# First raw-Bass version of an eight-head graph attention layer with residual, ELU and layer norm: projection and score setup, then a hardware loop over row blocks and heads with a fused normalisation tail

A Trainium2 kernel in raw Bass, reviewed for correctness before it was run.

## The reference

~~~python
import numpy as np
import jax
import jax.numpy as jnp
def _softmax(x, axis=-1):
    return jax.nn.softmax(x, axis=axis)
def _gelu(x):
    return jax.nn.gelu(x, approximate=True)
def _silu(x):
    return jax.nn.silu(x)
def _sigmoid(x):
    return jax.nn.sigmoid(x)
def _layernorm(x, axis=-1, eps=1e-5):
    m = jnp.mean(x, axis=axis, keepdims=True)
    v = jnp.var(x, axis=axis, keepdims=True)
    return (x - m) / jnp.sqrt(v + eps)
def _scatter_add(tgt, idx, src, axis=0):
    return tgt.at[idx].add(src)
def _segment_sum(src, seg, n):
    return jax.ops.segment_sum(src, seg, n)
kernel_name = 'mk_adj_resnorm_d1_adj_512_1c831e'
def setup_inputs(seed: int = 0):
    np.random.seed(seed)
    _w = jnp.asarray
    def _rec_inputs():
        import jax
        import jax.numpy as jnp
        _gk = jax.random.key(seed)
        x = -0.0005963 + 1.001 * jax.random.normal(jax.random.fold_in(_gk, 1), (6144, 512), jnp.float32)
        _a = jax.random.bernoulli(jax.random.fold_in(_gk, 2), 0.00520833, (6144, 6144))
        _a = jnp.logical_or(_a, jnp.swapaxes(_a, -1, -2))
        _a = jnp.logical_or(_a, jnp.eye(6144, dtype=bool))
        adj = _a.astype(jnp.int32)
        return x, adj
    x, adj = _rec_inputs()
    def _L0_gnn_setup():
        import jax, jax.numpy as jnp
        import numpy as np
        N = 6144
        IN_FEATS = 512
        OUT_FEATS = 64
        NHEADS = 8
        ALPHA = 0.2
        NEG_BIG = -9000000000000000.0
        key = jax.random.key(seed)
        k_x, k_adj, k_w, k_a1, k_a2 = jax.random.split(key, 5)
        x = jax.random.normal(k_x, (N, IN_FEATS), dtype=jnp.float32)
        adj = jax.random.randint(k_adj, (N, N), 0, 2, dtype=jnp.int32)
        gain = 1.414
        bw = gain * np.sqrt(6.0 / (IN_FEATS + OUT_FEATS))
        W = jax.random.uniform(k_w, (NHEADS, IN_FEATS, OUT_FEATS), jnp.float32, -bw, bw)
        ba = gain * np.sqrt(6.0 / (OUT_FEATS + 1))
        a1 = jax.random.uniform(k_a1, (NHEADS, OUT_FEATS), jnp.float32, -ba, ba)
        a2 = jax.random.uniform(k_a2, (NHEADS, OUT_FEATS), jnp.float32, -ba, ba)
        return {'x': x, 'adj': adj, 'W': W, 'a1': a1, 'a2': a2}
    _L0_gnn_all = _L0_gnn_setup()
    _L0_gnn_in = {k: v for k, v in _L0_gnn_all.items() if k in ('W', 'a1', 'a2', )}
    del _L0_gnn_all
    return {
        "x": x,
        "adj": adj,
        "L0_gnn_W": _L0_gnn_in["W"],
        "L0_gnn_a1": _L0_gnn_in["a1"],
        "L0_gnn_a2": _L0_gnn_in["a2"],
    }
def reference(x, adj, L0_gnn_W, L0_gnn_a1, L0_gnn_a2):
    import jax
    import jax.numpy as jnp
    def _L0_gnn_ref(x, adj, W, a1, a2):
        import jax, jax.numpy as jnp
        import numpy as np
        N = 6144
        IN_FEATS = 512
        OUT_FEATS = 64
        NHEADS = 8
        ALPHA = 0.2
        NEG_BIG = -9000000000000000.0
        h = jnp.einsum('ni,hif->hnf', x, W)
        s1 = jnp.einsum('hnf,hf->hn', h, a1)
        s2 = jnp.einsum('hnf,hf->hn', h, a2)
        scores = jax.nn.leaky_relu(s1[:, :, None] + s2[:, None, :], negative_slope=ALPHA)
        scores = jnp.where(adj[None] > 0, scores, NEG_BIG)
        att = jax.nn.softmax(scores, axis=-1)
        out = jnp.einsum('hnm,hmf->hnf', att, h)
        out = jnp.transpose(out, (1, 0, 2)).reshape(N, NHEADS * OUT_FEATS)
        return jax.nn.elu(out)
    x = _layernorm(x + _L0_gnn_ref(x, adj, L0_gnn_W, L0_gnn_a1, L0_gnn_a2), axis=-1)
    return x
_drawn_inputs = setup_inputs
def setup_inputs(seed=0):
    import zlib
    import numpy as np
    out = dict(_drawn_inputs(seed))
    spreads = {}
    factors = {}
    for name, (base, spread) in spreads.items():
        noise = np.random.default_rng([zlib.crc32(name.encode()), seed]).standard_normal(out[name].shape)
        drawn = base * np.exp(spread * noise) if base else spread * noise
        out[name] = jnp.asarray(drawn.astype(out[name].dtype))
    for name, factor in factors.items():
        out[name] = (out[name] * factor).astype(out[name].dtype)
    return out
~~~

## The kernel

A first version; none has passed the check yet.

The first block projects x through all heads in fp32, folds a1 and a2 into the weights to get both score vectors, and stores h and the score rows in DRAM scratch. The second block loops over 48 row blocks and 8 heads. It builds masked leaky-ReLU scores on VectorE, takes the exponential with its row sum on ScalarE, transposes the weights through TensorE and accumulates them against h. Each row block ends with ELU, the residual add and a layer norm whose reciprocal standard deviation comes from a power on GpSimd. Explicit semaphores order every engine, and `adj_row` and `e_t` each serve twice to save SBUF.

~~~python
def build(nc, x, x_t, adj, adj_t, w, a1, a2, out):
    from contextlib import ExitStack
    import concourse.bass as bass
    from concourse import mybir
    f32, f16, i32 = mybir.dt.float32, mybir.dt.float16, mybir.dt.int32
    ALU = mybir.AluOpType
    ACT = mybir.ActivationFunctionType
    AX = mybir.AxisListType
    RMAX = bass.bass_isa.ReduceOp.max
    ds = bass.ds
    P = 128
    N, D = x.shape
    H = a1.shape[0]
    F = a1.shape[1]
    KT = D // P
    MT = N // P
    CHUNK = 512
    CHUNKS = N // CHUNK
    TPC = CHUNK // P
    SLOPE = 0.2
    NEG_BIG = 9.0e15
    EPS = 1e-5
    h_dram = nc.dram_tensor("h_scratch", [MT, P, D], f32, kind="Internal").ap()
    s_rows_dram = nc.dram_tensor("s_rows_scratch", [2 * H, N], f32, kind="Internal").ap()
    keep = ExitStack()
    with keep:
        def sem(name):
            return keep.enter_context(nc.semaphore(name))
        s_col = keep.enter_context(nc.sbuf_tensor("s_col", [P, MT, 2 * H], f32))
        ident = keep.enter_context(nc.sbuf_tensor("ident", [P, P], f32))
        with ExitStack() as ph:
            def sb(name, shape, dt):
                return ph.enter_context(nc.sbuf_tensor(name, shape, dt))
            w_sb = sb("w_sb", [P, KT, D], f32)
            a_b = sb("a_b", [P, 2, D], f32)
            wa_prod = sb("wa_prod", [P, 2, D], f32)
            wa = sb("wa", [P, KT, 2 * H], f32)
            xt_sb = sb("xt_sb", [P, KT, N], f32)
            h_sb = sb("h_sb", [P, 2, D], f32)
            s_t = sb("s_t", [2 * H, N], f32)
            ps_s = ph.enter_context(nc.psum_tensor("ps_s", [P, 1024], f32))
            ps_t = ph.enter_context(nc.psum_tensor("ps_t", [P, 2, CHUNK], f32))
            ps_h = ph.enter_context(nc.psum_tensor("ps_h", [P, 4, D], f32))
            w_loaded, a_loaded, x_loaded = sem("w_loaded"), sem("a_loaded"), [sem(f"x_loaded{c}") for c in range(CHUNKS)]
            id_zero, id_ready = sem("id_zero"), sem("id_ready")
            wa_prod_done, wa_ready = sem("wa_prod_done"), sem("wa_ready")
            s_done, s_col_ready = sem("s_done"), sem("s_col_ready")
            st_done, st_ready = sem("st_done"), sem("st_ready")
            h_done, h_copied, h_stored, rows_stored = sem("h_done"), sem("h_copied"), sem("h_stored"), sem("rows_stored")
            block = ph.enter_context(nc.Block())
            @block.sync
            def _(sp):
                sp.dma_start(w_sb[:], w.rearrange("(t p) c -> p t c", p=P)).then_inc(w_loaded, 16)
                for a, src in enumerate((a1, a2)):
                    flat = src.rearrange("h f -> (h f)")[None, :]
                    sp.dma_start(a_b[:, a, :], flat.broadcast_to([P, D])).then_inc(a_loaded, 16)
                for c in range(CHUNKS):
                    part = x_t[:, c * CHUNK:(c + 1) * CHUNK].rearrange("(t p) n -> p t n", p=P)
                    sp.dma_start(xt_sb[:, :, c * CHUNK:(c + 1) * CHUNK], part).then_inc(x_loaded[c], 16)
                sp.wait_ge(st_ready, CHUNKS)
                sp.dma_start(s_rows_dram, s_t[:]).then_inc(rows_stored, 16)
                for m in range(MT):
                    sp.wait_ge(h_copied, m + 1)
                    sp.dma_start(h_dram[m], h_sb[:, m % 2, :]).then_inc(h_stored, 16)
                sp.wait_ge(h_stored, 16 * MT)
                sp.wait_ge(rows_stored, 16)
            @block.gpsimd
            def _(pool):
                nc.gpsimd.memset(ident[:], 0.0).then_inc(id_zero, 1)
                pool.wait_ge(id_zero, 1)
                nc.gpsimd.affine_select(out=ident[:], in_=ident[:], compare_op=ALU.not_equal, fill=1.0, base=0,
                                        pattern=[[-1, P]], channel_multiplier=1).then_inc(id_ready, 1)
            @block.vector
            def _(dve):
                dve.wait_ge(w_loaded, 16)
                dve.wait_ge(a_loaded, 32)
                for n in range(2 * KT):
                    a, k = n % 2, n // 2
                    if n >= 2:
                        dve.wait_ge(wa_ready, n - 1)
                    nc.vector.tensor_tensor(wa_prod[:, n % 2, :], w_sb[:, k, :], a_b[:, a, :],
                                            ALU.mult).then_inc(wa_prod_done, 1)
                    dve.wait_ge(wa_prod_done, n + 1)
                    nc.vector.tensor_reduce(wa[:, k, a * H:(a + 1) * H],
                                            wa_prod[:, n % 2, :].rearrange("p (h f) -> p h f", f=F),
                                            axis=AX.X, op=ALU.add).then_inc(wa_ready, 1)
                dve.wait_ge(s_done, MT)
                nc.vector.tensor_copy(s_col[:].rearrange("p m s -> p (m s)"),
                                      ps_s[:, 0:MT * 2 * H]).then_inc(s_col_ready, 1)
            @block.tensor
            def _(pe):
                pe.wait_ge(wa_ready, 2 * KT)
                for m in range(MT):
                    if m % TPC == 0:
                        pe.wait_ge(x_loaded[m // TPC], 16)
                    for k in range(KT):
                        last = nc.tensor.matmul(ps_s[:, m * 2 * H:(m + 1) * 2 * H], xt_sb[:, k, m * P:(m + 1) * P],
                                                wa[:, k, :], start=k == 0, stop=k == KT - 1)
                    last.then_inc(s_done, 1)
                pe.wait_ge(id_ready, 1)
                pe.wait_ge(s_col_ready, 1)
                for c in range(CHUNKS):
                    if c >= 2:
                        pe.wait_ge(st_ready, c - 1)
                    for t in range(TPC):
                        last = nc.tensor.transpose(ps_t[0:2 * H, c % 2, t * P:(t + 1) * P],
                                                   s_col[:, c * TPC + t, :], ident[:])
                    last.then_inc(st_done, 1)
                for m in range(MT):
                    if m >= 4:
                        pe.wait_ge(h_copied, m - 3)
                    for k in range(KT):
                        last = nc.tensor.matmul(ps_h[:, m % 4, :], xt_sb[:, k, m * P:(m + 1) * P], w_sb[:, k, :],
                                                start=k == 0, stop=k == KT - 1)
                    last.then_inc(h_done, 1)
            @block.scalar
            def _(act):
                for c in range(CHUNKS):
                    act.wait_ge(st_done, c + 1)
                    nc.scalar.copy(s_t[:, c * CHUNK:(c + 1) * CHUNK], ps_t[0:2 * H, c % 2, :]).then_inc(st_ready, 1)
                for m in range(MT):
                    act.wait_ge(h_done, m + 1)
                    if m >= 2:
                        act.wait_ge(h_stored, 16 * (m - 1))
                    nc.scalar.copy(h_sb[:, m % 2, :], ps_h[:, m % 4, :]).then_inc(h_copied, 1)
        with ExitStack() as ph:
            def sb(name, shape, dt):
                return ph.enter_context(nc.sbuf_tensor(name, shape, dt))
            adj_row = sb("adj_row", [P, N], i32)
            mask = sb("mask", [P, N], f32)
            s2_b = sb("s2_b", [P, N], f32)
            score = sb("score", [P, N], f32)
            e_t = sb("e_t", [P, MT, P], f32)
            h_head = sb("h_head", [P, MT, F], f32)
            x_row = sb("x_row", [P, D], f32)
            att = sb("att", [P, D], f32)
            elu_n = sb("elu_n", [P, D], f32)
            y_row = sb("y_row", [P, D], f32)
            neg_max = sb("neg_max", [P, 1], f32)
            den = sb("den", [P, 1], f32)
            rden = sb("rden", [P, 1], f32)
            stats = sb("stats", [P, 6], f32)
            mv = sb("mv", [P, 2], f32)
            rstd = sb("rstd", [P, 1], f32)
            expo = sb("expo", [P, 1], f32)
            neg_off = adj_row[:].bitcast(f32)
            scaled = e_t[:].rearrange("p m n -> p (m n)")
            ps_e = ph.enter_context(nc.psum_tensor("ps_e", [P, 2, 4 * P], f32))
            ps_o = ph.enter_context(nc.psum_tensor("ps_o", [P, 512], f32))
            TG = MT // 4
            g_adj, g_x, g_s2, g_h = sem("g_adj"), sem("g_x"), sem("g_s2"), sem("g_h")
            g_mask, g_off = sem("g_mask"), sem("g_off")
            g_dve, g_exp, g_tr, g_trc, g_pv = sem("g_dve"), sem("g_exp"), sem("g_tr"), sem("g_trc"), sem("g_pv")
            g_att, g_tail, g_elu, g_pow, g_y, g_out = sem("g_att"), sem("g_tail"), sem("g_elu"), sem("g_pow"), sem("g_y"), sem("g_out")
            g_ex = sem("g_ex")
            block = ph.enter_context(nc.Block())
            STEPS = 5
            TAIL = 5
            @block.sync
            def _(sp):
                with sp.Fori(0, MT) as i:
                    with sp.If(i > 0):
                        sp.wait_ge(g_exp, i * H)
                        sp.wait_ge(g_y, i)
                    sp.dma_start(adj_row[:], adj[ds(i * P, P), :]).then_inc(g_adj, 16)
                    sp.dma_start(x_row[:], x[ds(i * P, P), :]).then_inc(g_x, 16)
                    with sp.Fori(0, H) as h:
                        with sp.If(i * H + h > 0):
                            sp.wait_ge(g_exp, i * H + h)
                            sp.wait_ge(g_pv, i * H + h)
                        sp.dma_start(s2_b[:], s_rows_dram[ds(h + H, 1), :].broadcast_to([P, N])).then_inc(g_s2, 16)
                        sp.dma_start(h_head[:], h_dram.rearrange("m p (h f) -> h p m f", f=F)[ds(h, 1)]
                                     .rearrange("a p m f -> (a p) m f")).then_inc(g_h, 16)
                    sp.wait_ge(g_y, i + 1)
                    sp.dma_start(out[ds(i * P, P), :], y_row[:]).then_inc(g_out, 16)
                    sp.wait_ge(g_out, i * 16 + 16)
                sp.wait_ge(g_out, 16 * MT)
            @block.vector
            def _(dve):
                with dve.Fori(0, MT) as i:
                    dve.wait_ge(g_adj, i * 16 + 16)
                    nc.vector.tensor_scalar(mask[:], adj_row[:], 0.0, None, ALU.is_gt).then_inc(g_mask, 1)
                    dve.wait_ge(g_mask, i + 1)
                    nc.vector.tensor_scalar(neg_off, mask[:], -1.0, NEG_BIG, ALU.add, ALU.mult).then_inc(g_off, 1)
                    dve.wait_ge(g_off, i + 1)
                    with dve.Fori(0, H) as h:
                        n = dve.snap(i * H + h)
                        base = dve.snap(n * STEPS)
                        s1 = s_col[:, ds(i, 1), ds(h, 1)].rearrange("p a b -> p (a b)")
                        dve.wait_ge(g_s2, n * 16 + 16)
                        with dve.If(n > 0):
                            dve.wait_ge(g_pv, n)
                        nc.vector.tensor_scalar(scaled, s2_b[:], s1, SLOPE, ALU.add, ALU.mult).then_inc(g_dve, 1)
                        dve.wait_ge(g_dve, base + 1)
                        nc.vector.scalar_tensor_tensor(out=score[:], in0=s2_b[:], scalar=s1, in1=scaled,
                                                       op0=ALU.add, op1=ALU.max).then_inc(g_dve, 1)
                        dve.wait_ge(g_dve, base + 2)
                        nc.vector.tensor_tensor(score[:], score[:], mask[:], ALU.mult).then_inc(g_dve, 1)
                        dve.wait_ge(g_dve, base + 3)
                        nc.vector.tensor_tensor(score[:], score[:], neg_off, ALU.add).then_inc(g_dve, 1)
                        dve.wait_ge(g_dve, base + 4)
                        nc.vector.tensor_reduce(neg_max[:], score[:], axis=AX.X, op=ALU.max, negate=True).then_inc(g_dve, 1)
                        dve.wait_ge(g_exp, n + 1)
                        nc.vector.reciprocal(rden[:], den[:]).then_inc(g_ex, 1)
                        dve.wait_ge(g_ex, n + 1)
                        dve.wait_ge(g_pv, n + 1)
                        nc.vector.tensor_scalar(att[:, ds(h * F, F)], ps_o[:, 0:F], rden[:], None,
                                                ALU.mult).then_inc(g_att, 1)
                    tail = dve.snap(i * TAIL)
                    dve.wait_ge(g_att, i * H + H)
                    nc.vector.tensor_scalar_min(elu_n[:], att[:], 0.0).then_inc(g_tail, 1)
                    dve.wait_ge(g_elu, i + 1)
                    dve.wait_ge(g_x, i * 16 + 16)
                    nc.vector.scalar_tensor_tensor(out=elu_n[:], in0=elu_n[:], scalar=-1.0, in1=x_row[:],
                                                   op0=ALU.add, op1=ALU.add).then_inc(g_tail, 1)
                    dve.wait_ge(g_tail, tail + 2)
                    nc.vector.scalar_tensor_tensor(out=att[:], in0=att[:], scalar=0.0, in1=elu_n[:],
                                                   op0=ALU.max, op1=ALU.add).then_inc(g_tail, 1)
                    dve.wait_ge(g_tail, tail + 3)
                    nc.vector.bn_stats(stats[:], att[:]).then_inc(g_tail, 1)
                    dve.wait_ge(g_tail, tail + 4)
                    nc.vector.bn_aggr(mv[:], stats[:]).then_inc(g_tail, 1)
                    dve.wait_ge(g_pow, i * 2 + 2)
                    with dve.If(i > 0):
                        dve.wait_ge(g_out, i * 16)
                    nc.vector.tensor_scalar(y_row[:], att[:], mv[:, 0:1], rstd[:], ALU.subtract,
                                            ALU.mult).then_inc(g_y, 1)
                    dve.wait_ge(g_y, i + 1)
            @block.gpsimd
            def _(pool):
                nc.gpsimd.memset(expo[:], -0.5).then_inc(g_pow, 1)
                with pool.Fori(0, MT) as i:
                    pool.wait_ge(g_tail, i * TAIL + TAIL)
                    pool.wait_ge(g_pow, i * 2 + 1)
                    nc.gpsimd.tensor_scalar(mv[:, 1:2], mv[:, 1:2], EPS, None, ALU.add).then_inc(g_pow, 1)
                    pool.wait_ge(g_pow, i * 2 + 2)
                    nc.gpsimd.tensor_tensor(rstd[:], mv[:, 1:2], expo[:], ALU.pow).then_inc(g_pow, 1)
            @block.scalar
            def _(act):
                with act.Fori(0, MT) as i:
                    with act.Fori(0, H) as h:
                        n = act.snap(i * H + h)
                        act.wait_ge(g_dve, n * STEPS + STEPS)
                        nc.scalar.activation(score[:], score[:], ACT.Exp, bias=neg_max[:],
                                             accum_out=den[:]).then_inc(g_exp, 1)
                        for g in range(TG):
                            act.wait_ge(g_tr, n * TG + (g + 1))
                            nc.scalar.copy(e_t[:, g * 4:(g + 1) * 4, :].rearrange("p a b -> p (a b)"),
                                           ps_e[:, g % 2, :]).then_inc(g_trc, 1)
                    act.wait_ge(g_tail, i * TAIL + 1)
                    nc.scalar.activation(elu_n[:], elu_n[:], ACT.Exp).then_inc(g_elu, 1)
            @block.tensor
            def _(pe):
                with pe.Fori(0, MT) as i:
                    with pe.Fori(0, H) as h:
                        n = pe.snap(i * H + h)
                        pe.wait_ge(g_exp, n + 1)
                        for g in range(TG):
                            if g >= 2:
                                pe.wait_ge(g_trc, n * TG + (g - 1))
                            for t in range(4):
                                m = g * 4 + t
                                last = nc.tensor.transpose(ps_e[:, g % 2, t * P:(t + 1) * P],
                                                           score[:, m * P:(m + 1) * P], ident[:])
                            last.then_inc(g_tr, 1)
                        pe.wait_ge(g_trc, n * TG + TG)
                        pe.wait_ge(g_h, n * 16 + 16)
                        with pe.If(n > 0):
                            pe.wait_ge(g_att, n)
                        for m in range(MT):
                            last = nc.tensor.matmul(ps_o[:, 0:F], e_t[:, m, :], h_head[:, m, :],
                                                    start=m == 0, stop=m == MT - 1)
                        last.then_inc(g_pv, 1)
def kernel(x, adj, L0_gnn_W, L0_gnn_a1, L0_gnn_a2):
    import numpy as np
    import concourse.bacc as bacc
    from concourse import mybir
    from concourse.bass_utils import run_bass_kernel_spmd
    nc = bacc.Bacc("TRN2", target_bir_lowering=False, num_devices=1)
    x, adj, w = np.asarray(x), np.asarray(adj), np.asarray(L0_gnn_W)
    layouts = {
        "x": x, "x_t": x.T, "adj": adj, "adj_t": adj.T,
        "w": w.transpose(1, 0, 2).reshape(w.shape[1], -1),
        "a1": np.asarray(L0_gnn_a1), "a2": np.asarray(L0_gnn_a2),
    }
    arrays, args = {}, []
    for name, a in layouts.items():
        a = np.ascontiguousarray(a)
        arrays[f"in_{name}"] = a
        args.append(nc.dram_tensor(f"in_{name}", a.shape, mybir.dt.from_np(a.dtype), kind="ExternalInput").ap())
    args.append(nc.dram_tensor("out_y", x.shape, mybir.dt.float32, kind="ExternalOutput").ap())
    build(nc, *args)
    r = run_bass_kernel_spmd(nc, [arrays], core_ids=[0])
    return r.results[0]["out_y"]
~~~

## The check

The check is the build for the chip, then a run in the instruction-level simulator with its race detector on. The run must end, and the outputs must be finite and agree with the reference within bounds. The ways it can end:

A. it passes
B. a data race: two accesses to the same memory (SBUF, PSUM or DRAM) that nothing orders, a PSUM bank conflict among them
C. a semaphore race: a wait that different increments can meet, or an increment or clear that is not ordered with a wait and can change what the wait sees
D. deadlock or hang: instructions wait on each other for ever, whether the build finds the cycle, the simulator stops, or the run times out
E. NaN or inf turns up in an output or on the way
F. wrong values: finite, but they differ from the reference by more than the check allows
G. a read of memory that was never written or still holds another tile's data, or an access out of bounds
H. the build refuses the kernel: no space, an operand or instruction that the hardware rules do not allow, or a check of the builder such as low-precision accumulation
I. the chip stops the program with an error

## The review, before the run

**Space.** Phase one takes about 147 KB per partition and all eight PSUM banks (`ps_s` 2, `ps_t` 2, `ps_h` 4). Phase two takes about 147 KB and three banks. Both fit.

**Phase one, compute order.**
- `wa_prod` has two slots. Product n waits for `wa_ready` n-1, so reduce n-2 has finished.
- Each `ps_s` group is 16 columns, and 512/16 is whole, so no group crosses a bank. DVE reads after `s_done` 48.
- `ps_t` alternates banks under `st_ready` c-1, and `ps_h` rotates four banks under `h_copied` m-3. Both are safe.
- Each x chunk has its own semaphore. `a_loaded` is awaited only at its full 32.

**Phase one, stores.** `act.wait_ge(h_stored, 16 * (m - 1))` guards a two-slot `h_sb`. When copy m waits, stores m-2 and m-1 may both be in flight on `h_stored`. At m=2 the wait is for 16 while 32 may be coming. The Trainium skill's page on DMA says completion is not FIFO per issuing engine, and asks for one semaphore per in-flight slot. A detector that treats the two stores as unordered would report this first, as a semaphore race. One that treats the queue as ordered accepts it.

**Phase two, attention loop.**
- `adj_row` is reloaded after `g_exp` reaches i*H, past the last `neg_off` read.
- `s2_b` and `h_head` reload after `g_exp` and `g_pv` reach n, with one load in flight per semaphore.
- `scaled` aliases `e_t`. DVE waits for `g_pv` n before overwriting it, and ACT refills it only after DVE's five steps.
- `ps_e` alternates banks with `g_trc` g-1, and all 12 copies are awaited before the product.
- `ps_o` is rewritten only after `g_att` n.
- `den` and `rden` are ordered by `g_exp`, `g_ex` and in-order DVE work.

**Phase two, tail.** Count `g_pow`. The `expo` memset makes it 1. In trip i the epsilon add makes it 2i+2 and the power makes it 2i+3. GpSimd's own waits, `i * 2 + 1` and `i * 2 + 2`, match this count. VectorE waits with `dve.wait_ge(g_pow, i * 2 + 2)`, which is met by the add.

The next VectorE instruction reads `rstd[:]`, which `nc.gpsimd.tensor_tensor(rstd[:], ..., ALU.pow)` is only about to write. Nothing else orders the two: `g_out` comes from the earlier store, and `g_tail` precedes both. At i=0 the wait is for 2 and the power delivers 3, so VectorE may read `rstd` before its first write. Later trips may use the previous block's value.

The same missing edge leaves the next trip's `bn_aggr` write to `mv[:, 1:2]` unordered with the power's read. The wait should be `i * 2 + 3`.

The rest of the tail holds. `g_tail` runs 1 to 5 per trip, ACT waits for +1 and GpSimd for +5. `y_row` is protected by `g_out`.

**Numerics and layout.** The mask offset is 0 or -9e15, and the diagonal guarantees an edge. The transposes put keys on partitions, matching `h_head`. bn_stats sees 512 values. ELU is max(v,0)+exp(min(v,0))-1.

**Deadlock.** Every wait has a producer that does not depend on it, and the totals match over 384 head trips.

**Least trust.** The `g_pow` wait in front of `y_row`: a GpSimd write and a VectorE read of `rstd` with no order. The `h_stored` wait is second, and it runs earlier if the detector objects to it. An uninitialised read of `rstd` is another face of the first fault.

Chances: A 3%, B 50%, C 33%, D 2%, E 3%, F 1%, G 4%, H 4%, I 0%.

Forecast: B

## The result

The version failed with a semaphore race.

~~~text
SemaphoreRace: Activation (I-745) waits for semaphore $124 h_stored >= 16, which can be met by SP (I-70) (incremented it to 16) and also by SP (I-72) (incremented it to 32): on hardware the wait may pass after either.
~~~

## The repair

A later version passed the same check. Against the failing version:

~~~diff
--- before.py
+++ after.py
@@ -46,7 +46,8 @@
             wa_prod_done, wa_ready = sem("wa_prod_done"), sem("wa_ready")
             s_done, s_col_ready = sem("s_done"), sem("s_col_ready")
             st_done, st_ready = sem("st_done"), sem("st_ready")
-            h_done, h_copied, h_stored, rows_stored = sem("h_done"), sem("h_copied"), sem("h_stored"), sem("rows_stored")
+            h_done, h_copied, rows_stored = sem("h_done"), sem("h_copied"), sem("rows_stored")
+            h_stored = [sem("h_stored0"), sem("h_stored1")]
             block = ph.enter_context(nc.Block())
             @block.sync
             def _(sp):
@@ -61,8 +62,9 @@
                 sp.dma_start(s_rows_dram, s_t[:]).then_inc(rows_stored, 16)
                 for m in range(MT):
                     sp.wait_ge(h_copied, m + 1)
-                    sp.dma_start(h_dram[m], h_sb[:, m % 2, :]).then_inc(h_stored, 16)
-                sp.wait_ge(h_stored, 16 * MT)
+                    sp.dma_start(h_dram[m], h_sb[:, m % 2, :]).then_inc(h_stored[m % 2], 16)
+                for slot in range(2):
+                    sp.wait_ge(h_stored[slot], 16 * MT // 2)
                 sp.wait_ge(rows_stored, 16)
             @block.gpsimd
             def _(pool):
@@ -121,7 +123,7 @@
                 for m in range(MT):
                     act.wait_ge(h_done, m + 1)
                     if m >= 2:
-                        act.wait_ge(h_stored, 16 * (m - 1))
+                        act.wait_ge(h_stored[m % 2], 16 * (m // 2))
                     nc.scalar.copy(h_sb[:, m % 2, :], ps_h[:, m % 4, :]).then_inc(h_copied, 1)
         with ExitStack() as ph:
             def sb(name, shape, dt):
@@ -151,30 +153,26 @@
             g_adj, g_x, g_s2, g_h = sem("g_adj"), sem("g_x"), sem("g_s2"), sem("g_h")
             g_mask, g_off = sem("g_mask"), sem("g_off")
             g_dve, g_exp, g_tr, g_trc, g_pv = sem("g_dve"), sem("g_exp"), sem("g_tr"), sem("g_trc"), sem("g_pv")
-            g_att, g_tail, g_elu, g_pow, g_y, g_out = sem("g_att"), sem("g_tail"), sem("g_elu"), sem("g_pow"), sem("g_y"), sem("g_out")
-            g_ex = sem("g_ex")
+            g_tail, g_elu, g_pow, g_y, g_out = sem("g_tail"), sem("g_elu"), sem("g_pow"), sem("g_y"), sem("g_out")
+            g_ex, g_free = sem("g_ex"), sem("g_free")
             block = ph.enter_context(nc.Block())
             STEPS = 5
-            TAIL = 5
+            TAIL = 6
             @block.sync
             def _(sp):
+                sp.sem_inc(g_free, 1)
+                sp.sem_inc(g_out, 16)
                 with sp.Fori(0, MT) as i:
-                    with sp.If(i > 0):
-                        sp.wait_ge(g_exp, i * H)
-                        sp.wait_ge(g_y, i)
                     sp.dma_start(adj_row[:], adj[ds(i * P, P), :]).then_inc(g_adj, 16)
                     sp.dma_start(x_row[:], x[ds(i * P, P), :]).then_inc(g_x, 16)
                     with sp.Fori(0, H) as h:
-                        with sp.If(i * H + h > 0):
-                            sp.wait_ge(g_exp, i * H + h)
-                            sp.wait_ge(g_pv, i * H + h)
+                        sp.wait_ge(g_free, i * H + h + 1)
                         sp.dma_start(s2_b[:], s_rows_dram[ds(h + H, 1), :].broadcast_to([P, N])).then_inc(g_s2, 16)
                         sp.dma_start(h_head[:], h_dram.rearrange("m p (h f) -> h p m f", f=F)[ds(h, 1)]
                                      .rearrange("a p m f -> (a p) m f")).then_inc(g_h, 16)
                     sp.wait_ge(g_y, i + 1)
                     sp.dma_start(out[ds(i * P, P), :], y_row[:]).then_inc(g_out, 16)
-                    sp.wait_ge(g_out, i * 16 + 16)
-                sp.wait_ge(g_out, 16 * MT)
+                sp.wait_ge(g_out, 16 * MT + 16)
             @block.vector
             def _(dve):
                 with dve.Fori(0, MT) as i:
@@ -182,20 +180,18 @@
                     nc.vector.tensor_scalar(mask[:], adj_row[:], 0.0, None, ALU.is_gt).then_inc(g_mask, 1)
                     dve.wait_ge(g_mask, i + 1)
                     nc.vector.tensor_scalar(neg_off, mask[:], -1.0, NEG_BIG, ALU.add, ALU.mult).then_inc(g_off, 1)
-                    dve.wait_ge(g_off, i + 1)
                     with dve.Fori(0, H) as h:
                         n = dve.snap(i * H + h)
                         base = dve.snap(n * STEPS)
                         s1 = s_col[:, ds(i, 1), ds(h, 1)].rearrange("p a b -> p (a b)")
                         dve.wait_ge(g_s2, n * 16 + 16)
-                        with dve.If(n > 0):
-                            dve.wait_ge(g_pv, n)
                         nc.vector.tensor_scalar(scaled, s2_b[:], s1, SLOPE, ALU.add, ALU.mult).then_inc(g_dve, 1)
                         dve.wait_ge(g_dve, base + 1)
                         nc.vector.scalar_tensor_tensor(out=score[:], in0=s2_b[:], scalar=s1, in1=scaled,
                                                        op0=ALU.add, op1=ALU.max).then_inc(g_dve, 1)
                         dve.wait_ge(g_dve, base + 2)
                         nc.vector.tensor_tensor(score[:], score[:], mask[:], ALU.mult).then_inc(g_dve, 1)
+                        dve.wait_ge(g_off, i + 1)
                         dve.wait_ge(g_dve, base + 3)
                         nc.vector.tensor_tensor(score[:], score[:], neg_off, ALU.add).then_inc(g_dve, 1)
                         dve.wait_ge(g_dve, base + 4)
@@ -205,9 +201,9 @@
                         dve.wait_ge(g_ex, n + 1)
                         dve.wait_ge(g_pv, n + 1)
                         nc.vector.tensor_scalar(att[:, ds(h * F, F)], ps_o[:, 0:F], rden[:], None,
-                                                ALU.mult).then_inc(g_att, 1)
+                                                ALU.mult).then_inc(g_free, 1)
                     tail = dve.snap(i * TAIL)
-                    dve.wait_ge(g_att, i * H + H)
+                    dve.wait_ge(g_free, i * H + H + 1)
                     nc.vector.tensor_scalar_min(elu_n[:], att[:], 0.0).then_inc(g_tail, 1)
                     dve.wait_ge(g_elu, i + 1)
                     dve.wait_ge(g_x, i * 16 + 16)
@@ -218,22 +214,20 @@
                                                    op0=ALU.max, op1=ALU.add).then_inc(g_tail, 1)
                     dve.wait_ge(g_tail, tail + 3)
                     nc.vector.bn_stats(stats[:], att[:]).then_inc(g_tail, 1)
-                    dve.wait_ge(g_tail, tail + 4)
+                    dve.drain()
                     nc.vector.bn_aggr(mv[:], stats[:]).then_inc(g_tail, 1)
-                    dve.wait_ge(g_pow, i * 2 + 2)
-                    with dve.If(i > 0):
-                        dve.wait_ge(g_out, i * 16)
+                    dve.wait_ge(g_tail, tail + 5)
+                    nc.vector.tensor_scalar_add(mv[:, 1:2], mv[:, 1:2], EPS).then_inc(g_tail, 1)
+                    dve.wait_ge(g_out, i * 16 + 16)
+                    dve.wait_ge(g_pow, i + 2)
                     nc.vector.tensor_scalar(y_row[:], att[:], mv[:, 0:1], rstd[:], ALU.subtract,
                                             ALU.mult).then_inc(g_y, 1)
-                    dve.wait_ge(g_y, i + 1)
             @block.gpsimd
             def _(pool):
                 nc.gpsimd.memset(expo[:], -0.5).then_inc(g_pow, 1)
+                pool.wait_ge(g_pow, 1)
                 with pool.Fori(0, MT) as i:
                     pool.wait_ge(g_tail, i * TAIL + TAIL)
-                    pool.wait_ge(g_pow, i * 2 + 1)
-                    nc.gpsimd.tensor_scalar(mv[:, 1:2], mv[:, 1:2], EPS, None, ALU.add).then_inc(g_pow, 1)
-                    pool.wait_ge(g_pow, i * 2 + 2)
                     nc.gpsimd.tensor_tensor(rstd[:], mv[:, 1:2], expo[:], ALU.pow).then_inc(g_pow, 1)
             @block.scalar
             def _(act):
@@ -265,8 +259,7 @@
                             last.then_inc(g_tr, 1)
                         pe.wait_ge(g_trc, n * TG + TG)
                         pe.wait_ge(g_h, n * 16 + 16)
-                        with pe.If(n > 0):
-                            pe.wait_ge(g_att, n)
+                        pe.wait_ge(g_free, n + 1)
                         for m in range(MT):
                             last = nc.tensor.matmul(ps_o[:, 0:F], e_t[:, m, :], h_head[:, m, :],
                                                     start=m == 0, stop=m == MT - 1)
~~~

## Which parts matter

Each of these was run through the same check:

- only the part of the repair at lines 185 to 192 (from `dve.wait_ge(g_off, i + 1)`) of the failing version: failed with a semaphore race, as before
- the repair without its part at lines 168 to 177 (from `with sp.If(i * H + h > 0):`) of the failing version: failed with a semaphore race ("SemaphoreRace: The program ends on core 0 but no engine of the core is ordered after these semaphore increments. Wait for each on core 0 before the program ends (a plain Pool drain also waits for Pool's own DMAs): /   semaphore $142 g_out: SP (I-952) (incremented it to 784)")
- the repair without its part at lines 185 to 192 (from `dve.wait_ge(g_off, i + 1)`) of the failing version: passed the check

## Why

**The fault.** All 48 stores of h increment one semaphore: `sp.dma_start(h_dram[m], h_sb[:, m % 2, :]).then_inc(h_stored, 16)`. The ScalarE side waits for a running total before reusing a slot: `act.wait_ge(h_stored, 16 * (m - 1))`.

**The order of events.**
- ScalarE makes copies 0 and 1 with no store wait, because of `if m >= 2:`. They raise `h_copied` to 1 and then 2.
- SP waits only for `h_copied` between stores. It can issue store 0 from slot 0 and store 1 from slot 1 without waiting for either to complete.
- At m = 2 ScalarE waits for 16 * (2 - 1) = 16, which is intended to mean that store 0 has finished and slot 0 is free.
- Store 1 may already be in flight, and each store adds 16. No wait orders their increments on `h_stored`, so the value 16 can come from either.

The tool names this wait, `h_stored >= 16`, and the two SP increments, to 16 and to 32. The pattern repeats: at m = 3 the wait is 32 while stores 1 and 2 may both be in flight. The tool reported the first case.

**What removes it.** The repair makes `h_stored` a list of two and increments `h_stored[m % 2]`. ScalarE waits for `act.wait_ge(h_stored[m % 2], 16 * (m // 2))`. When that wait is met, exactly m // 2 stores have been issued on that slot's semaphore. The next one on it, store m, needs copy m, which comes after the wait. The threshold is therefore the full sum of everything issued on that semaphore, and no other increment can meet it. At the end each semaphore is awaited at 16 * 48 // 2 = 384, its 24 stores.

This cures the fault: the wait now follows the store that reads the slot about to be overwritten.

**What the runs of parts say.**
- The part at lines 185 to 192 alone failed as before. The repair without it passed. Dropping the early `g_off` wait and the conditional `g_pv` wait is neither enough to cure the failure nor needed for the pass.
- The repair without lines 168 to 177 failed on `g_out`. That mixture keeps the repair's `sp.sem_inc(g_out, 16)` but ends on the old `sp.wait_ge(g_out, 16 * MT)`. The total is 16 + 768 = 784 and the wait is only 768, so the last store is not awaited. This comes from the mixture. The failing version has no initial increment, so its 768 is the full total.

**What the evidence does not settle.** No run applied the `h_stored` lines alone. The failing version appears to hold a second fault that the first report hid. `g_pow` is 1 after the memset, 2i + 2 after the epsilon add and 2i + 3 after the power, yet VectorE waits for `i * 2 + 2` before reading `rstd`.

The repair moves the add to VectorE. The power of trip i then raises `g_pow` to i + 2, which `dve.wait_ge(g_pow, i + 2)` awaits. By this count the `h_stored` lines alone would not make the kernel correct (not run). Which of the remaining phase-two edits the checker needs is also not shown.

## On a chip

It could do harm on a chip. The Trainium skill's page on DMA says that two DMAs in flight on one semaphore can meet a threshold through a mix of their per-engine increments before the earlier one has landed. Copy 2 could then overwrite slot 0 while store 0 still reads it, leaving wrong h in DRAM. This rests on that page and the code; no chip run of this kernel is shown.

## The review in hindsight

The review named the cause and chose another letter. It quoted the `h_stored` wait, took m=2, counted 16 against 32 and cited the rule of one semaphore per in-flight slot. It then left the verdict open: "A detector that treats the two stores as unordered would report this first, as a semaphore race. One that treats the queue as ordered accepts it." The second branch was kept without support. The page it had just cited says completion is not FIFO per issuing engine, so two increments could meet the wait.

The kernel showed the same contrast: `x_loaded` has one semaphore per chunk, and `a_loaded` is awaited only at its full 32.

It then ranked the `g_pow` wait above this one, though the `h_stored` wait lies in the earlier block. Its count for `g_pow` agrees with the code, and the repair changes those lines, but no run isolates them.

## What to carry to other kernels

For each wait on a DMA semaphore, list the DMAs that may be issued on it before the wait passes. Check that its threshold is the full sum of those, apart from any that its engine issues only after it has waited for the counted ones; a smaller running total over several in-flight transfers can be met by the wrong one, even if one engine issued them all. With an n-slot staging buffer, give each slot its own semaphore and count that slot's uses. When an initial increment is added to a semaphore, raise each wait that counts its transfers by the same amount, the final one included, or a transfer can go unawaited.
